# A change to a kernel

A Trainium2 kernel in Tile for eight cores. Each change is traced through the code before it is run; then its result is given, and at the end why.

## The inputs

From the reference program:

~~~python
kernel_name = 'mk_adaln_d1_jaxref_r4_1663d6'
~~~

The reference program's inputs, by name, type and shape, before any split over the cores:

~~~text
L0_attn_hidden_states: bfloat16 [2, 2048, 512]
L0_attn_in_proj_w: bfloat16 [2048, 512]
L0_attn_conv_w: bfloat16 [1024, 1, 4]
L0_attn_conv_b: bfloat16 [1024]
L0_attn_x_proj_w: bfloat16 [160, 1024]
L0_attn_dt_proj_w: bfloat16 [1024, 128]
L0_attn_dt_proj_b: bfloat16 [1024]
L0_attn_A_log: bfloat16 [1024, 16]
L0_attn_D: bfloat16 [1024]
L0_attn_out_proj_w: bfloat16 [512, 1024]
L0_ffn_factors: bfloat16 [8, 512, 512]
L0_ffn_bias: bfloat16 [512]
L0_c: bfloat16 [2, 512]
L0_wmod: bfloat16 [512, 3072]
~~~

## The kernel

This version passes the check below.

~~~python
from contextlib import ExitStack
import numpy as np
import concourse.bass as bass
from concourse import mybir
BF = mybir.dt.bfloat16
F32 = mybir.dt.float32
AF = mybir.ActivationFunctionType
ALU = mybir.AluOpType
GROUPS = [list(range(8))]
W8 = ("core_a", "core_b", "hbm")
P = 128
NST = 16
EPS = 1e-5
NCH = 4
TC = 512
H = 256
NG = NCH * NST
WARM = 5
def input_shard_spec():
    return {
        "L0_attn_hidden_states": ("core_a", None, None),
        "L0_attn_x_proj_w": (None, W8),
        "L0_attn_dt_proj_w": (W8, None),
        "L0_attn_dt_proj_b": (W8,),
        "L0_attn_A_log": (W8, None),
        "L0_attn_D": (W8,),
        "L0_attn_out_proj_w": (None, W8),
        "L0_ffn_factors": (None, W8, None),
        "L0_wmod": (None, W8),
    }
def kernel(tc, ins, outs):
    nc = tc.nc
    x = ins["L0_attn_hidden_states"]
    out = outs[0]
    table_np = np.zeros((8, 4), np.float32)
    for r in range(8):
        table_np[r, r // 4] = 1.0
        table_np[r, 2] = 0.0 if r % 4 == 0 else 1.0
    table_dram = nc.inline_tensor(table_np, name="core_table")
    with ExitStack() as es:
        const = es.enter_context(tc.sbuf_pool(name="const", bufs=1))
        work = es.enter_context(tc.sbuf_pool(name="work", bufs=2))
        small = es.enter_context(tc.sbuf_pool(name="small", bufs=4))
        bcp = es.enter_context(tc.sbuf_pool(name="bcp", bufs=2))
        scp = es.enter_context(tc.sbuf_pool(name="scp", bufs=3))
        psm = es.enter_context(tc.psum_pool(name="psm", bufs=3))
        psb = es.enter_context(tc.psum_pool(name="psb", bufs=2))
        psy = es.enter_context(tc.psum_pool(name="psy", bufs=1))
        es.enter_context(tc.manual_schedule())
        open_colls = []
        ncoll = [0]
        def exchange(dst, src, **word):
            while open_colls:
                yield
            open_colls.append(1)
            ncoll[0] += 1
            with tc.collective(replica_groups=GROUPS, shared_outs=[dst], sems=1, stream=f"x{ncoll[0] % 4}") as cc:
                yield
                (recv,) = cc.sems
                inc = cc.remote_dma_broadcast_einops(dst, src, remote_sem=recv, **word)
                cc.wait_inc(recv, inc, acquire=[dst])
            open_colls.pop()
            yield
        def gather(dst, src, pat="R p f -> S p R f"):
            return exchange(dst, src, repeat=pat)
        def a2a(dst, src, pat="R p S f -> S p R f"):
            return exchange(dst, src, rearrange=pat)
        def run(g):
            for _ in g:
                pass
        zero1 = const.tile([P, 1], F32, name="zero1")
        nc.vector.memset(zero1[:], 0.0)
        warm = const.tile([P, 1], F32, name="warm")
        nc.scalar.activation(warm[:], zero1[:], AF.Silu)
        ones = const.tile([P, P], F32, name="ones")
        nc.gpsimd.memset(ones[:], 1.0)
        ident = const.tile([P, P], BF, name="ident")
        nc.gpsimd.affine_select(out=ident[:], in_=ones[:], pattern=[[1, P]], base=0, channel_multiplier=-1,
                                compare_op=ALU.is_equal, fill=0.0)
        cmod = const.tile([8, P], BF, name="cmod")
        nc.scalar.dma_start(out=cmod[:], in_=ins["L0_c"][:, :].rearrange("b (k p) -> (b k) p", p=P))
        wmod = bcp.tile([P, 4, 384], BF, name="wmod", tag="Ct")
        nc.sync.dma_start(out=wmod[:], in_=ins["L0_wmod"][:, :].rearrange("(k p) n -> p k n", p=P))
        convb = const.tile([8, P], BF, name="convb")
        nc.scalar.dma_start(out=convb[:], in_=ins["L0_attn_conv_b"][:].rearrange("(k p) -> k p", p=P))
        convw = const.tile([P, 8, 4], BF, name="convw")
        nc.scalar.dma_start(out=convw[:], in_=ins["L0_attn_conv_w"][:, :, :].rearrange("(k p) o t -> p k (o t)", p=P))
        winh = [bcp.tile([P, 4, 512], BF, name=f"winh{i}", tag="Bt") for i in range(2)]
        w_in = ins["L0_attn_in_proj_w"]
        def load_wh(i):
            nc.sync.dma_start(out=winh[i // 2][:, 2 * (i % 2):2 * (i % 2) + 2, :],
                              in_=w_in[i * 256:(i + 1) * 256, :].rearrange("(e p) h -> p e h", p=P))
        load_wh(0)
        pid = nc.sync.partition_id()
        q = pid % 4
        win = bcp.tile([P, 512], BF, name="win", tag="Ct")
        xr = [const.tile([P, 512], BF, name=f"xr{c}") for c in range(NCH)]
        def load_x(c):
            nc.sync.dma_start(out=xr[c][:], in_=x[0, bass.ds(q * P + c * TC, P), :])
        xh = const.tile([P, 512], BF, name="xh")
        nc.vector.memset(xh[:], 0.0)
        x4 = x[0].rearrange("(c t) h -> c t h", c=NCH)
        t0 = (q * P + 509) % 512
        nc.sync.dma_start(out=xh[0:3, :], in_=x4[0, bass.ds(t0, 3), :])
        nc.sync.dma_start(out=xh[3:12, :], in_=x4[bass.ds((q + 3) // 4, 3), bass.ds(t0, 3), :])
        load_x(0)
        tab = const.tile([P, 4], F32, name="tab")
        nc.sync.dma_start(out=tab[:], in_=table_dram[bass.ds(pid, 1), :].rearrange("a b -> (a b)").partition_broadcast(P))
        for i in range(1, 4):
            load_wh(i)
        wxp0 = const.tile([P, P], BF, name="wxp0")
        nc.sync.dma_start(out=wxp0[:], in_=ins["L0_attn_x_proj_w"][0:P, :])
        wxp1 = const.tile([32, P], BF, name="wxp1")
        nc.sync.dma_start(out=wxp1[:], in_=ins["L0_attn_x_proj_w"][P:160, :])
        nc.sync.dma_start(out=win[:], in_=w_in[bass.ds(pid * P + 1024, P), :])
        load_x(1)
        dtw = const.tile([P, P], BF, name="dtw")
        nc.sync.dma_start(out=dtw[:], in_=ins["L0_attn_dt_proj_w"][:, :])
        dtb = const.tile([P, 1], BF, name="dtb")
        nc.sync.dma_start(out=dtb[:], in_=ins["L0_attn_dt_proj_b"][:].rearrange("(p o) -> p o", o=1))
        alog = const.tile([P, NST], BF, name="alog")
        nc.sync.dma_start(out=alog[:], in_=ins["L0_attn_A_log"][:, :])
        dvec = const.tile([P, 1], BF, name="dvec")
        nc.sync.dma_start(out=dvec[:], in_=ins["L0_attn_D"][:].rearrange("(p o) -> p o", o=1))
        load_x(2)
        load_x(3)
        wout = const.tile([P, 4, P], BF, name="wout")
        nc.sync.dma_start(out=wout[:], in_=ins["L0_attn_out_proj_w"][:, :].rearrange("(k p) e -> p k e", p=P))
        biasr = const.tile([1, 512], BF, name="biasr")
        nc.sync.dma_start(out=biasr[:], in_=ins["L0_ffn_bias"][:].rearrange("(o e) -> o e", o=1))
        epst = const.tile([P, 1], F32, name="epst")
        nc.gpsimd.memset(epst[:], EPS)
        nhalf = const.tile([P, 1], F32, name="nhalf")
        nc.gpsimd.memset(nhalf[:], -0.5)
        onesb = const.tile([16, P], BF, name="onesb")
        S = [const.tile([P, 4, 2, H + 2], BF, name=f"S{g}") for g in range(4)]
        for g in range(4):
            nc.gpsimd.memset(S[g][:, :, :, 0:1], 0.0)
        nc.gpsimd.memset(onesb[:], 1.0)
        def ln_stats(src, rows, on_pool):
            st = small.tile([P, 6], F32, name="st")
            nc.vector.bn_stats(st[:rows], src)
            mvt = small.tile([P, 2], F32, name="mvt")
            nc.vector.bn_aggr(mvt[:rows], st[:rows])
            rs = small.tile([P, 1], F32, name="rs")
            if on_pool:
                ve = small.tile([P, 1], F32, name="ve")
                nc.gpsimd.tensor_tensor(out=ve[:rows], in0=mvt[:rows, 1:2], in1=epst[:rows], op=ALU.add)
                nc.gpsimd.tensor_tensor(out=rs[:rows], in0=ve[:rows], in1=nhalf[:rows], op=ALU.pow)
            else:
                lv = small.tile([P, 1], F32, name="ve")
                nc.scalar.activation(lv[:rows], mvt[:rows, 1:2], AF.Ln, bias=epst[:rows])
                nc.scalar.activation(rs[:rows], lv[:rows], AF.Exp, scale=-0.5)
            return mvt, rs
        def normalize(src, rows, dst, st):
            nc.vector.tensor_scalar(out=dst, in0=src, scalar1=st[0][:rows, 0:1], scalar2=st[1][:rows],
                                    op0=ALU.subtract, op1=ALU.mult)
        WT = [const.tile([P, 8, 512], BF, name=f"WT{a}") for a in range(2)]
        wt_my = work.tile([P, 512], BF, name="wt_my", tag="xn0", bufs=1)
        mods = const.tile([P, 6], F32, name="mods")
        modall = const.tile([P, 8, 6], F32, name="modall")
        gmod = gather(modall[:], mods[:])
        next(gmod)
        def transpose_w(src, pool_, tag):
            tp = pool_.tile([P, 512], BF, name="tpw", tag=tag)
            for k in range(4):
                nc.tensor.transpose(tp[:, k * P:(k + 1) * P], src[:, k * P:(k + 1) * P], ident[:])
            return tp
        def make_wt(e):
            tp = transpose_w(winh[e // 4][:, e % 4, :], psy, "yp")
            if e % 2:
                nc.scalar.activation(WT[0][:, e, :], tp[:], AF.Copy)
            else:
                nc.vector.tensor_copy(WT[0][:, e, :], tp[:])
        ctp = psm.tile([P, 8], BF, name="ctp", tag="mm")
        nc.tensor.transpose(ctp[:], cmod[:], ident[0:8, 0:8])
        csil = const.tile([P, 8], BF, name="csil")
        nc.scalar.activation(csil[:], ctp[:], AF.Silu)
        cbp = psm.tile([P, 8], BF, name="cbp", tag="mm")
        nc.tensor.transpose(cbp[:], convb[:], ident[0:8, 0:8])
        cbt = const.tile([P, 8], F32, name="cbt")
        nc.vector.tensor_copy(cbt[:], cbp[:])
        modp = psm.tile([P, 3, 2], F32, name="modp", tag="mm")
        for j in range(3):
            for k in range(4):
                nc.tensor.matmul(modp[:, j, :], lhsT=wmod[:, k, j * P:(j + 1) * P],
                                 rhs=csil[:, k::4], start=(k == 0), stop=(k == 3))
        nc.vector.tensor_copy(mods[:], modp[:].rearrange("p j b -> p (j b)"))
        run(gmod)
        make_wt(0)
        make_wt(1)
        xn0 = work.tile([P, 512], BF, name="xn0", bufs=1, tag="xn1")
        mv0 = const.tile([P, 2, 2], F32, name="mv0")
        for i, src in enumerate((xh, xr[0])):
            st = small.tile([P, 6], F32, name="st")
            nc.vector.bn_stats(st[:], src[:])
            if i == 1:
                make_wt(2)
            nc.vector.bn_aggr(mv0[:, i, :], st[:])
        ve0 = const.tile([P, 2], F32, name="ve0")
        nc.gpsimd.tensor_tensor(out=ve0[:], in0=mv0[:, :, 1], in1=epst[:].to_broadcast([P, 2]), op=ALU.add)
        rs0 = const.tile([P, 2], F32, name="rs0")
        nc.gpsimd.tensor_tensor(out=rs0[:], in0=ve0[:], in1=nhalf[:].to_broadcast([P, 2]), op=ALU.pow)
        make_wt(3)
        convwf = const.tile([P, 32], F32, name="convwf")
        nc.vector.tensor_copy(convwf[:], convw[:].rearrange("p k t -> p (k t)"))
        cdiag = work.tile([P, 32, P], BF, name="cdiag", tag="OR", bufs=1)
        def conv_diag(i):
            if i % 4 < 2:
                nc.vector.tensor_scalar(out=cdiag[:, i, :], in0=ident[:], scalar1=convwf[:, i:i + 1], scalar2=None, op0=ALU.mult)
            elif i % 4 == 2:
                nc.scalar.activation(cdiag[:, i, :], ident[:], AF.Copy, scale=convwf[:, i:i + 1])
            else:
                nc.gpsimd.tensor_tensor(out=cdiag[:, i, :], in0=ident[:], in1=convwf[:, i:i + 1].to_broadcast([P, P]), op=ALU.mult)
        for i in range(4):
            conv_diag(i)
        make_wt(4)
        normalize(xr[0][:], P, xn0[:], (mv0[:, 1, :], rs0[:, 1:2]))
        normalize(xh[:], P, xh[:], (mv0[:, 0, :], rs0[:, 0:1]))
        tx = psm.tile([P, 4, P], BF, name="tx", tag="mm")
        for k in range(4):
            nc.tensor.transpose(tx[:, k, :], xn0[:, k * P:(k + 1) * P], ident[:])
        th = psm.tile([P, 4, 12], BF, name="th", tag="po", bufs=1)
        for k in range(4):
            nc.tensor.transpose(th[:, k, :], xh[0:12, k * P:(k + 1) * P], ident[0:12, 0:12])
        XPT = const.tile([P, 8, 160], BF, name="XPT")
        xp_my = const.tile([P, 160], BF, name="xp_my")
        mv3 = modall[:].rearrange("p r (j b) -> p (r j) b", b=2)
        mtmp = const.tile([P, 24], F32, name="mtmp")
        nc.vector.tensor_scalar(out=mtmp[:], in0=mv3[:, :, 0], scalar1=tab[:, 0:1], scalar2=None, op0=ALU.mult)
        m = const.tile([P, 24], F32, name="m")
        nc.vector.scalar_tensor_tensor(out=m[:], in0=mv3[:, :, 1], scalar=tab[:, 1:2], in1=mtmp[:], op0=ALU.mult, op1=ALU.add)
        ca1 = const.tile([P, 4], F32, name="ca1")
        nc.vector.tensor_scalar(out=ca1[:], in0=m[:, 4:8], scalar1=1.0, scalar2=None, op0=ALU.add)
        sa, sb = m[:, 0:4], m[:, 12:16]
        w = P + 3
        hTs = {(0,): const.tile([P, 4, 1, w], BF, name="hT0"),
               (1,): const.tile([P, 4, 1, w], BF, name="hT1"),
               (2, 3): const.tile([P, 4, 2, w], BF, name="hT2")}
        thv = th[:].rearrange("p k (c f) -> p k c f", f=3)
        def modulate(eng_scalar, dst, src, k):
            if eng_scalar:
                nc.scalar.activation(dst, src, AF.Identity, scale=ca1[:, k:k + 1], bias=sa[:, k:k + 1])
            else:
                nc.vector.tensor_scalar(out=dst, in0=src, scalar1=ca1[:, k:k + 1], scalar2=sa[:, k:k + 1], op0=ALU.mult, op1=ALU.add)
        h0 = hTs[(0,)]
        for k in range(4):
            modulate(k % 2, h0[:, k, 0, 3:w], tx[:, k, :], k)
            modulate(not k % 2, h0[:, k, :, 0:3], thv[:, k, 0:1, :], k)
        nc.vector.tensor_scalar(out=h0[:, :, 0, 0:3], in0=h0[:, :, 0, 0:3], scalar1=tab[:, 2:3], scalar2=None, op0=ALU.mult)
        pwarm = psy.tile([P, TC], F32, name="pwarm", tag="yp")
        for _ in range(WARM):
            nc.tensor.matmul(pwarm[:], lhsT=ident[:], rhs=xr[0][:], start=True, stop=True)
        UA, GA, DL, BC = [None] * NCH, [None] * NCH, [None] * NCH, [None] * NCH
        def deint(ap):
            return ap.rearrange("p t (j two) -> p t two j", two=2)
        def par_out(ap):
            return ap.rearrange("p t (two j) -> p t two j", two=2)
        def inproj(chs, e, ):
            nt = len(chs)
            pp = psm.tile([P, nt, w], F32, name="ph", tag="mm")
            for k in range(4):
                nc.tensor.matmul(pp[:], lhsT=WT[0][:, e, k * P:(k + 1) * P], rhs=hTs[chs][:, k, :, :], start=(k == 0), stop=(k == 3))
            return pp
        def evac_h(chs, e, pp, dve):
            hp = work.tile([P, len(chs), w], BF, name=f"hp{len(chs)}", bufs=3)
            if dve:
                nc.vector.tensor_copy(hp[:], pp[:])
            else:
                nc.scalar.activation(hp[:], pp[:], AF.Copy)
            return hp
        def conv(chs, e, hp, pool_, tag):
            pc = pool_.tile([P, len(chs), P], F32, name="pc", tag=tag)
            for t in range(4):
                nc.tensor.matmul(pc[:], lhsT=cdiag[:, e * 4 + t, :], rhs=hp[:, :, t:t + P], start=(t == 0), stop=(t == 3))
            return pc
        def evac_u(u, e, pc, silu):
            nc.scalar.activation(par_out(u[:, e]), deint(pc[:]), AF.Silu if silu else AF.Identity, bias=cbt[:, e:e + 1])
        def gate(chs, e):
            pp = psm.tile([P, len(chs), P], F32, name="pg", tag="mm")
            for k in range(4):
                nc.tensor.matmul(pp[:], lhsT=WT[1][:, e, k * P:(k + 1) * P], rhs=hTs[chs][:, k, :, 3:w], start=(k == 0), stop=(k == 3))
            return pp
        def evac_g(gt, e, pp, silu):
            nc.scalar.activation(par_out(gt[:, e]), deint(pp[:]), AF.Silu if silu else AF.Copy)
        def send_tile(nt, name):
            return work.tile([P, 8, nt, P], BF, name=name, tag=f"ugs{nt}", bufs=2)
        def recv_tile(nt, name):
            return const.tile([P, 8, nt, P], BF, name=name)
        def fl(t):
            return t[:].rearrange("p r t f -> p r (t f)")
        def xproj(chs, u):
            nt = len(chs)
            dl = work.tile([P, nt * P], BF, name="dl", bufs=1)
            bc = work.tile([32, nt * P], BF, name="bc", bufs=1)
            pd = psm.tile([P, nt, P], F32, name="pd", tag="mm")
            for e in range(8):
                nc.tensor.matmul(pd[:], lhsT=XPT[:, e, 0:P], rhs=u[:, e], start=(e == 0), stop=(e == 7))
            pb = psm.tile([32, nt, P], F32, name="pb", tag="mm")
            for e in range(8):
                nc.tensor.matmul(pb[:], lhsT=XPT[:, e, P:160], rhs=u[:, e], start=(e == 0), stop=(e == 7))
            yield
            nc.scalar.activation(dl[:], pd[:].rearrange("p t f -> p (t f)"), AF.Copy)
            nc.scalar.activation(bc[:], pb[:].rearrange("p t f -> p (t f)"), AF.Copy)
            yield dl, bc
        def send_dl_bc(chs, dl, bc):
            nt = len(chs)
            DLt = recv_tile(nt, f"DL{chs[0]}")
            yield from gather(fl(DLt), dl[:])
            BCd = nc.dram_tensor(f"BC{chs[0]}", [32, nt * 2, 8, 64], BF)
            yield from gather(BCd[:, :, :, :], bc[:].rearrange("p (t j) -> p t j", j=64), "R p t j -> S p t R j")
            for t, c in enumerate(chs):
                DL[c] = DLt[:, :, t, :]
                BC[c] = BCd[:, 2 * t:2 * t + 2, :, :].rearrange("n t r j -> n t (r j)")
        def send_u(chs, u):
            Ut = recv_tile(len(chs), f"U{chs[0]}")
            yield from a2a(fl(Ut), fl(u))
            for t, c in enumerate(chs):
                UA[c] = Ut[:, :, t, :]
        def send_g(chs, gt):
            Gt = recv_tile(len(chs), f"G{chs[0]}")
            yield from a2a(fl(Gt), fl(gt))
            for t, c in enumerate(chs):
                GA[c] = Gt[:, :, t, :]
        def front_now(chs, u, raw, side):
            pps, pcs = {}, {}
            for e in range(2):
                pps[e] = inproj(chs, e)
            for e in range(9):
                if e < 8:
                    hp = evac_h(chs, e, pps.pop(e), raw or e % 2 == 0)
                    if e < 6:
                        pps[e + 2] = inproj(chs, e + 2)
                    side(e)
                    pcs[e] = conv(chs, e, hp, psb, "pb2")
                if e > 0:
                    pc = pcs.pop(e - 1)
                    evac_u(u, e - 1, pc, True)
        c0, c1 = (0,), (1,)
        sts, xns = {}, {}
        gG = gather(WT[1][:], wt_my[:])
        gX = gather(XPT[:], xp_my[:])
        def ln_late(c, e):
            if e == 0:
                sts[c] = ln_stats(xr[c][:], P, True)
            else:
                xns[c] = work.tile([P, 512], BF, name=f"xn{c}", tag=f"xn{c % 2}", bufs=1)
                normalize(xr[c][:], P, xns[c][:], sts[c])
        def side0(e):
            if e < 7:
                for i in range(4 * e + 4, 4 * e + 8):
                    conv_diag(i)
            if e < 3:
                make_wt(5 + e)
            if e == 3:
                side0.tpx = psy.tile([P, 160], BF, name="tpx", tag="yp")
                nc.tensor.transpose(side0.tpx[:, 0:P], wxp0[:], ident[:])
                nc.tensor.transpose(side0.tpx[:, P:160], wxp1[:], ident[0:32, 0:32])
            if e == 5:
                nc.vector.tensor_copy(xp_my[:], side0.tpx[:])
                run(gX)
                next(gG)
                side0.tp = transpose_w(win, psy, "yp")
            if e == 7:
                nc.vector.tensor_copy(wt_my[:], side0.tp[:])
                run(gG)
        u0 = send_tile(1, "u0")
        next(gX)
        front_now(c0, u0, False, side0)
        ln_late(1, 0)
        ln_late(1, 1)
        xg = xproj(c0, u0)
        next(xg)
        dl, bc = next(xg)
        run(send_dl_bc(c0, dl, bc))
        run(send_u(c0, u0))
        tx1 = psm.tile([P, 4, P], BF, name="tx", tag="mm")
        for k in range(4):
            nc.tensor.transpose(tx1[:, k, :], xns[1][:, k * P:(k + 1) * P], ident[:])
        modulate(0, hTs[c1][:, 0, :, 0:3], thv[:, 0, 1:2, :], 0)
        for k in range(4):
            if k:
                modulate(0, hTs[c1][:, k, :, 0:3], thv[:, k, 1:2, :], k)
            modulate(1, hTs[c1][:, k, 0, 3:w], tx1[:, k, :], k)
        nc.vector.tensor_scalar(out=m[:, 16:20], in0=m[:, 16:20], scalar1=1.0, scalar2=None, op0=ALU.add)
        cb1 = m[:, 16:20]
        gvs = {}
        for nm, i0 in (("ga", 8), ("gb", 20)):
            g_ = m[:, i0:i0 + 4]
            sg = const.tile([P, 4], F32, name=nm + "s")
            nc.vector.tensor_scalar(out=sg[:], in0=g_, scalar1=0.0, scalar2=2.0, op0=ALU.is_ge, op1=ALU.mult)
            ab = const.tile([P, 4], F32, name=nm + "a")
            nc.vector.scalar_tensor_tensor(out=ab[:], in0=g_, scalar=-1.0, in1=g_, op0=ALU.mult, op1=ALU.max)
            nc.vector.tensor_scalar(out=ab[:], in0=ab[:], scalar1=0.25, scalar2=None, op0=ALU.max)
            gv = const.tile([P, 4], F32, name=nm + "v")
            nc.vector.scalar_tensor_tensor(out=gv[:], in0=sg[:], scalar=-1.0, in1=ab[:], op0=ALU.add, op1=ALU.mult)
            gvs[nm] = gv
        aneg = const.tile([P, NST], F32, name="aneg")
        tp = psm.tile([P, P], BF, name="tpd", tag="mm")
        nc.tensor.transpose(tp[:], dtw[:], ident[:])
        dtwt = const.tile([P, P], BF, name="dtwt")
        nc.vector.tensor_copy(dtwt[:], tp[:])
        dtbf = const.tile([P, 1], F32, name="dtbf")
        nc.vector.tensor_copy(dtbf[:], dtb[:])
        dvf = const.tile([P, 1], F32, name="dvf")
        nc.vector.tensor_copy(dvf[:], dvec[:])
        ddiag = const.tile([P, P], BF, name="ddiag")
        nc.vector.tensor_scalar(out=ddiag[:], in0=ident[:], scalar1=dvf[:], scalar2=None, op0=ALU.mult)
        def pview(ap):
            return ap.rearrange("p r (t j) -> p t r j", t=2)
        chunk = [dict() for _ in range(NCH)]
        def prep(c):
            d = chunk[c]
            U = pview(UA[c])
            DLv = pview(DL[c])
            dt = work.tile([P, 2, TC], F32, name="dt")
            e1 = work.tile([P, 2, TC], F32, name="e1", bufs=1)
            for par in range(2):
                pd = psm.tile([P, TC], F32, name="pdt", tag="mm")
                nc.tensor.matmul(pd[:], lhsT=dtwt[:], rhs=DLv[:, par], start=True, stop=True)
                yield
                nc.scalar.activation(e1[:, par, :], pd[:], AF.Abs, bias=dtbf[:])
                if c > 0:
                    nc.scalar.activation(dt[:, par, :], pd[:], AF.Relu, bias=dtbf[:])
                else:
                    nc.vector.tensor_scalar(out=dt[:, par, :], in0=pd[:], scalar1=dtbf[:], scalar2=0.0, op0=ALU.add, op1=ALU.max)
            yield
            if c > 0:
                nc.scalar.activation(e1[:], e1[:], AF.Exp, scale=-1.0)
                nc.scalar.activation(e1[:], e1[:], AF.Ln, bias=1.0)
                yield
                yield
                nc.vector.tensor_tensor(out=dt[:], in0=dt[:], in1=e1[:], op=ALU.add)
            else:
                for par in range(2):
                    nc.scalar.activation(e1[:, par, :], e1[:, par, :], AF.Exp, scale=-1.0)
                    nc.scalar.activation(e1[:, par, :], e1[:, par, :], AF.Ln, bias=1.0)
                    nc.vector.tensor_tensor(out=dt[:, par, :], in0=dt[:, par, :], in1=e1[:, par, :], op=ALU.add)
            dts = work.tile([P, TC], F32, name="dts")
            nc.vector.tensor_tensor(out=dts[:], in0=dt[:, 0, :], in1=dt[:, 1, :], op=ALU.add)
            dtu = work.tile([P, 2, TC], BF, name="dtu")
            nc.vector.tensor_tensor(out=dtu[:].rearrange("p t (r j) -> p t r j", j=64), in0=dt[:].rearrange("p t (r j) -> p t r j", j=64), in1=U, op=ALU.mult)
            d.update(dt=dt, dts=dts, dtu=dtu, U=U)
            yield
        def side1(e):
            if e in (0, 1):
                ln_late(e + 2, 0)
            if e in (2, 3):
                ln_late(e, 1)
            if e >= 5:
                next(pg0)
        u1 = send_tile(1, "u1")
        pg0 = prep(0)
        front_now(c1, u1, True, side1)
        nc.scalar.preload_act_table_set("natural_log_exp_and_others")
        nc.scalar.activation(aneg[:], alog[:], AF.Exp)
        nc.vector.tensor_scalar(out=aneg[:], in0=aneg[:], scalar1=-1.0, scalar2=None, op0=ALU.mult)
        run(pg0)
        xg1 = xproj(c1, u1)
        next(xg1)
        for k in range(4):
            modulate(0, hTs[(2, 3)][:, k, :, 0:3], thv[:, k, 2:4, :], k)
        def prep_q0(c):
            d = chunk[c]
            bs = small.tile([16, TC], BF, name="bs", bufs=1)
            nc.sync.dma_start(out=bs[:], in_=BC[c][0:16, 0, :])
            cs = small.tile([16, TC], BF, name="cs", bufs=1)
            nc.sync.dma_start(out=cs[:], in_=BC[c][16:32, 0, :])
            yield
            bcm = small.tile([16, TC], BF, name="bcm", bufs=1)
            nc.vector.tensor_tensor(out=bcm[:], in0=bs[:], in1=cs[:], op=ALU.mult)
            pq = psm.tile([P, TC], F32, name="pq", tag="mm")
            nc.tensor.matmul(pq[:], lhsT=onesb[:], rhs=bcm[:], start=True, stop=True)
            yield
            q0 = work.tile([P, TC], BF, name="q0")
            nc.vector.tensor_tensor(out=q0[:], in0=pq[:], in1=d["dtu"][:, 0, :], op=ALU.mult)
            d["q0"] = q0
            yield
        def silu_run(*tiles):
            for t_ in tiles:
                f = t_[:].rearrange("p e t f -> p (e t f)")
                nc.scalar.activation(f, f, AF.Silu)
            nc.scalar.preload_act_table_set("natural_log_exp_and_others")
        def front(chs):
            nt = len(chs)
            hT = hTs[chs]
            prev = None
            for k in range(5):
                cur = None
                if k < 4:
                    cur = psm.tile([P, nt, P], BF, name="tph", tag="mm")
                    for t, c in enumerate(chs):
                        nc.tensor.transpose(cur[:, t, :], xns[c][:, k * P:(k + 1) * P], ident[:])
                if k > 0:
                    modulate(1, hT[:, k - 1, :, 3:w], prev[:], k - 1)
                prev = cur
                yield
            u = send_tile(nt, f"u{chs[0]}")
            pps, hps, pcs = {}, {}, {}
            for e in range(10):
                if 1 <= e <= 8:
                    hps[e - 1] = evac_h(chs, e - 1, pps.pop(e - 1), False)
                if e >= 3:
                    evac_u(u, e - 3, pcs.pop(e - 3), False)
                if e < 8:
                    pps[e] = inproj(chs, e)
                if e >= 2:
                    pcs[e - 2] = conv(chs, e - 2, hps.pop(e - 2), psm, "mm")
                yield
            evac_u(u, 7, pcs.pop(7), False)
            yield
            silu_run(u)
            yield
            xg = xproj(chs, u)
            next(xg)
            yield
            dl, bc = next(xg)
            yield
            yield from send_dl_bc(chs, dl, bc)
            yield from send_u(chs, u)
        def send1():
            dl, bc = next(xg1)
            yield
            yield from send_dl_bc(c1, dl, bc)
            yield from send_u(c1, u1)
        def gates01():
            for e in range(8):
                gate01(e)
                yield
            silu_run(graw)
            yield
            yield from send_g((0, 1), graw)
        def gate_raw(gchs, gt):
            prev = None
            for e in range(9):
                cur = gate(gchs, e) if e < 8 else None
                if e > 0:
                    evac_g(gt, e - 1, prev, False)
                prev = cur
                yield
        def gates(gchs):
            gt = send_tile(len(gchs), f"g{gchs[0]}")
            yield from gate_raw(gchs, gt)
            silu_run(gt)
            yield
            yield from send_g(gchs, gt)
        wts = {}
        def out_prep():
            tp = psm.tile([P, 512], BF, name="tpo", tag="mm")
            for k in range(4):
                nc.tensor.transpose(tp[:, k * P:(k + 1) * P], wout[:, k, :], ident[:])
            yield
            wo_my = work.tile([P, 512], BF, name="wo_my", tag="xn0", bufs=1)
            nc.scalar.activation(wo_my[:], tp[:], AF.Copy)
            WOF = const.tile([P, 12, 512], BF, name="WOF")
            WO, WF = WOF[:, 0:8], WOF[:, 8:12]
            yield from gather(WO, wo_my[:])
            wts.update(WO=WO, WF=WF)
            def gate_row(nm):
                gv = gvs[nm]
                rp = psm.tile([P, 512], F32, name="rp", tag="mm")
                for k in range(4):
                    dg = work.tile([P, P], F32, name="dg")
                    nc.scalar.activation(dg[:], ident[:], AF.Copy, scale=gv[:, k:k + 1])
                    nc.tensor.matmul(rp[:, k * P:(k + 1) * P], lhsT=ones[:], rhs=dg[:], start=True, stop=True)
                yield
                row = work.tile([P, 512], BF, name=nm + "row", bufs=1)
                nc.scalar.activation(row[:], rp[:], AF.Copy)
                yield row
            for row in gate_row("ga"):
                yield
            for e in range(8):
                nc.gpsimd.tensor_tensor(out=WO[:, e, :], in0=WO[:, e, :], in1=row[:], op=ALU.mult)
                yield
            fac = work.tile([64, 8, 512], BF, name="fac", tag="OR", bufs=1)
            nc.sync.dma_start(out=fac[:], in_=ins["L0_ffn_factors"][:, :, :].rearrange("r p e -> p r e"))
            for row in gate_row("gb"):
                yield
            pf = psm.tile([64, 512], F32, name="pf", tag="mm")
            for r in range(8):
                nc.tensor.matmul(pf[:], lhsT=ident[0:64, 0:64], rhs=fac[:, r, :], start=(r == 0), stop=(r == 7))
            yield
            wf_my = work.tile([64, 512], BF, name="wf_my", tag="xn0", bufs=1)
            nc.scalar.activation(wf_my[:], pf[:], AF.Copy, scale=float(8 ** -0.5))
            WFd = nc.dram_tensor("WFd", [8, 64, 512], BF)
            yield from gather(WFd[:, :, :], wf_my[:], "R p f -> S R p f")
            yield
            nc.sync.dma_start(out=WF, in_=WFd[:, :, :].rearrange("(k t) p e -> (t p) k e", t=2))
            yield
            br = const.tile([1, 512], BF, name="br")
            nc.vector.tensor_tensor(out=br[:], in0=biasr[:], in1=row[0:1, :], op=ALU.mult)
            for k in range(4):
                nc.gpsimd.tensor_tensor(out=WF[:, k, :], in0=WF[:, k, :], in1=row[:], op=ALU.mult)
                yield
            wts.update(br=br)
        def send_y(c):
            YR = work.tile([P, 8, P], BF, name="YR")
            chunk[c]["YR"] = YR
            yield from a2a(YR[:], chunk[c]["ys"][:])
        def out_phase(c):
            YR = chunk[c]["YR"]
            po = psm.tile([P, 512], F32, name="po", tag="po", bufs=1)
            nc.tensor.matmul(po[:], lhsT=ident[:], rhs=xr[c][:], start=True, stop=False)
            for e in range(8):
                nc.tensor.matmul(po[:], lhsT=YR[:, e, :], rhs=wts["WO"][:, e, :], start=False, stop=(e == 7))
            yield
            mvt, rs = ln_stats(po[:], P, True)
            yield
            nm = small.tile([P, 1], F32, name="nm")
            nc.vector.scalar_tensor_tensor(out=nm[:], in0=mvt[:, 0:1], scalar=-1.0, in1=rs[:], op0=ALU.mult, op1=ALU.mult)
            yield
            xn2 = work.tile([P, 512], BF, name="xn2", bufs=1)
            nc.scalar.activation(xn2[:], po[:], AF.Identity, scale=rs[:], bias=nm[:])
            yield
            h2 = work.tile([P, 4, P], BF, name="h2", bufs=1)
            tp = psm.tile([P, 4, P], BF, name="tp2", tag="mm")
            for k in range(4):
                nc.tensor.transpose(tp[:, k, :], xn2[:, k * P:(k + 1) * P], ident[:])
            yield
            for k in range(4):
                nc.scalar.activation(h2[:, k, :], tp[:, k, :], AF.Identity, scale=cb1[:, k:k + 1], bias=sb[:, k:k + 1])
            yield
            nc.tensor.matmul(po[:], lhsT=onesb[0:1, :], rhs=wts["br"][:], start=False, stop=False, skip_group_check=True)
            for k in range(4):
                nc.tensor.matmul(po[:], lhsT=h2[:, k, :], rhs=wts["WF"][:, k, :], start=False, stop=(k == 3), skip_group_check=True)
            yield
            ot = work.tile([P, 512], BF, name="ot", bufs=1)
            nc.scalar.activation(ot[:], po[:], AF.Copy)
            OR = work.tile([P, 8, 512], BF, name="OR", tag="OR", bufs=1)
            yield from gather(OR[:], ot[:])
            yield
            for b in range(2):
                nc.sync.dma_start(out=out[b, c * TC:(c + 1) * TC, :].rearrange("(q p) h -> p q h", p=P), in_=OR[:, 4 * b:4 * b + 4, :])
            yield
        graw = send_tile(2, "g01")
        def gate01(e):
            pp = psm.tile([P, 2, P], F32, name="pg", tag="mm")
            for t, chs in enumerate((c0, c1)):
                for k in range(4):
                    nc.tensor.matmul(pp[:, t, :], lhsT=WT[1][:, e, k * P:(k + 1) * P], rhs=hTs[chs][:, k, 0, 3:w], start=(k == 0), stop=(k == 3))
            nc.scalar.activation(par_out(graw[:, e]), deint(pp[:]), AF.Copy)
        Bts, Cts, As, Bs, Zs, yps = {}, {}, {}, {}, {}, {}
        def load_b(k):
            if 2 * k < NG:
                c, n = divmod(2 * k, NST)
                Bts[k] = bcp.tile([P, 2, 2, TC], BF, name="Bt", tag="Bt")
                nc.sync.dma_start(out=Bts[k][:], in_=BC[c][n:n + 2].partition_broadcast(P))
        def load_c(k):
            if 2 * k < NG:
                c, n = divmod(2 * k, NST)
                Cts[k] = bcp.tile([P, 2, 2, TC], BF, name="Ct", tag="Ct")
                nc.sync.dma_start(out=Cts[k][:], in_=BC[c][16 + n:18 + n].partition_broadcast(P))
        def exps(g):
            if g >= NG:
                return
            c, n = divmod(g, NST)
            d = chunk[c]
            a01 = scp.tile([P, 2, TC], BF, name="a01", bufs=4)
            nc.scalar.activation(a01[:], d["dt"][:], AF.Exp, scale=aneg[:, n:n + 1])
            a2 = scp.tile([P, TC], F32, name="a2")
            nc.scalar.activation(a2[:], d["dts"][:], AF.Exp, scale=aneg[:, n:n + 1])
            As[g] = (a01, a2)
        def input_b(g):
            if g >= NG:
                return
            c, n = divmod(g, NST)
            b = scp.tile([P, 2, TC], BF, name="b")
            nc.vector.tensor_tensor(out=b[:], in0=chunk[c]["dtu"][:], in1=Bts[g // 2][:, g % 2], op=ALU.mult)
            Bs[g] = b
        def input_p(g):
            if g >= NG:
                return
            b = Bs[g]
            pr = scp.tile([P, TC], BF, name="pr", bufs=2)
            nc.vector.tensor_tensor(out=pr[:], in0=As[g][0][:, 1, :], in1=b[:, 0, :], op=ALU.mult)
            pb2 = psb.tile([P, TC], F32, name="pb2")
            nc.tensor.matmul(pb2[:], lhsT=ident[:], rhs=b[:, 1, :], start=True, stop=False)
            nc.tensor.matmul(pb2[:], lhsT=ident[:], rhs=pr[:], start=False, stop=True)
            Bs[g] = pb2
        def scan(g):
            c, n = divmod(g, NST)
            s = S[n // 4]
            a2 = As[g][1]
            pb2 = Bs.pop(g)
            for bb in range(2):
                sl = slice(bb * H, (bb + 1) * H)
                nc.vector.tensor_tensor_scan(out=s[:, n % 4, bb, 1:H + 1], data0=a2[:, sl], data1=pb2[:, sl],
                                             initial=s[:, n % 4, bb, 0:1], op0=ALU.mult, op1=ALU.add)
        def outputs(g):
            c, n = divmod(g, NST)
            s = S[n // 4]
            a01 = As.pop(g)[0]
            z = scp.tile([P, 2, TC], BF, name="z", bufs=4)
            Ct = Cts[g // 2]
            nc.gpsimd.tensor_tensor(out=z[:, 1, :].rearrange("p (b h) -> p b h", b=2), in0=s[:, n % 4, :, 1:H + 1],
                                    in1=Ct[:, g % 2, 1, :].rearrange("p (b h) -> p b h", b=2), op=ALU.mult)
            w_ = scp.tile([P, 2, H], BF, name="w")
            nc.vector.tensor_tensor(out=w_[:], in0=a01[:, 0, :].rearrange("p (b h) -> p b h", b=2), in1=s[:, n % 4, :, 0:H], op=ALU.mult)
            nc.gpsimd.tensor_tensor(out=z[:, 0, :], in0=w_[:].rearrange("p b h -> p (b h)"), in1=Ct[:, g % 2, 0, :], op=ALU.mult)
            if n % 4 == 3 and c < NCH - 1:
                nc.gpsimd.tensor_copy(s[:, :, :, 0:1], s[:, :, :, H:H + 1])
            Zs[g] = z
        def accumulate(g):
            if g < 0 or g >= NG:
                return
            c, n = divmod(g, NST)
            d = chunk[c]
            if n == 0:
                yps[c] = psy.tile([P, 2, TC], F32, name="yp")
                for par in range(2):
                    nc.tensor.matmul(yps[c][:, par, :], lhsT=ddiag[:], rhs=d["U"][:, par], start=True, stop=False)
                nc.tensor.matmul(yps[c][:, 0, :], lhsT=ident[:], rhs=d["q0"][:], start=False, stop=False)
            z = Zs.pop(g)
            for par in (1, 0):
                nc.tensor.matmul(yps[c][:, par, :], lhsT=ident[:], rhs=z[:, par, :], start=False, stop=(n == NST - 1))
        def finish_y(c):
            ys = work.tile([P, 8, P], BF, name="ys", bufs=1)
            nc.vector.tensor_tensor(out=ys[:].rearrange("p r (j t) -> p t r j", t=2), in0=yps[c][:].rearrange("p t (r j) -> p t r j", j=64), in1=pview(GA[c]), op=ALU.mult)
            chunk[c]["ys"] = ys
        LAG = 3
        tasks = []
        TASKS = [
            (0, 1, lambda: prep_q0(0)),
            (0, 2, send1),
            (0, 2, gates01),
            (3, lambda g: 1 if g < 16 else 2, lambda: front((2, 3))),
            (8, 1, lambda: prep(1)),
            (12, 1, lambda: prep_q0(1)),
            (18, 1, out_prep),
            (19, 1, lambda: send_y(0)),
            (24, 1, lambda: prep(2)),
            (26, 1, lambda: gates((2, 3))),
            (29, 1, lambda: prep_q0(2)),
            (35, 1, lambda: send_y(1)),
            (36, 1, lambda: out_phase(0)),
            (40, 1, lambda: prep(3)),
            (45, 1, lambda: prep_q0(3)),
            (48, 1, lambda: out_phase(1)),
            (51, 1, lambda: send_y(2)),
            (55, 2, lambda: out_phase(2)),
        ]
        load_b(0)
        load_c(0)
        load_b(1)
        load_c(1)
        exps(0)
        exps(1)
        input_b(0)
        input_p(0)
        for g in range(NG):
            for start, rate, make in TASKS:
                if start == g:
                    tasks.append((rate, make()))
            exps(g + 2)
            input_b(g + 1)
            if g % 2 == 0:
                load_b(g // 2 + 2)
            scan(g)
            input_p(g + 1)
            outputs(g)
            if g % 2 == 1:
                load_c(g // 2 + 2)
            accumulate(g - LAG)
            if g % NST == LAG - 1 and g > NST:
                finish_y(g // NST - 1)
            for t in list(tasks):
                for _ in range(t[0](g) if callable(t[0]) else t[0]):
                    if next(t[1], "end") == "end":
                        tasks.remove(t)
                        break
        for t in tasks:
            run(t[1])
        for g in range(NG - LAG, NG):
            accumulate(g)
        finish_y(NCH - 1)
        run(send_y(NCH - 1))
        run(out_phase(NCH - 1))
~~~

## The check

Each version is built for the chip and then run in the instruction-level simulator with its race detector on. The run must end, and the outputs must be finite and agree with the reference within bounds. A version can fail by a data race, a semaphore race, a deadlock, NaN or inf, wrong values, a read of memory that it has not written, or a refusal by the build. The simulator fills memory that was never written with NaN and refuses most reads of bytes that still belong to an earlier tile. Tile gives a tile its slot at its first write; tiles of one tag take their slots in the order in which the code first writes them, while other ready work may be reordered; a deadlock over slots is found when the kernel is built. The race detector takes semaphore waits and drains, with what follows from them, as order. Queue order serves between TensorE's matmuls and transposes, except in the row-tile case below; on another engine it does not order a compute instruction's write after an earlier compute instruction's read, whatever the distance. It also counts as data races, when nothing orders them, two engines on one PSUM bank and 32-partition quadrant, reads included; two matmuls from different row tiles of one tiling mode into one bank and quadrant; and two Pool instructions in which different Q7 cores both read or both write the same 16 partitions, the cores being counted from each operand's start partition. A wait on an engine's compute instruction covers its earlier compute instructions. Most reads of SBUF or PSUM bytes last written under another tensor's name are refused, padding included.

## Change 1, to the kernel above

~~~diff
--- before.py
+++ after.py
@@ -133,9 +133,11 @@
         nhalf = const.tile([P, 1], F32, name="nhalf")
         nc.gpsimd.memset(nhalf[:], -0.5)
         onesb = const.tile([16, P], BF, name="onesb")
-        S = [const.tile([P, 4, 2, H + 2], BF, name=f"S{g}") for g in range(4)]
-        for g in range(4):
+        S = [const.tile([P, 4, 2, H + 2], BF, name=f"S{g}") for g in range(2)]
+        for g in range(2):
             nc.gpsimd.memset(S[g][:, :, :, 0:1], 0.0)
+        carry = const.tile([P, NST, 2, 1], BF, name="carry")
+        nc.gpsimd.memset(carry[:], 0.0)
         nc.gpsimd.memset(onesb[:], 1.0)
         def ln_stats(src, rows, on_pool):
             st = small.tile([P, 6], F32, name="st")
@@ -418,16 +420,17 @@
             for par in range(2):
                 pd = psm.tile([P, TC], F32, name="pdt", tag="mm")
                 nc.tensor.matmul(pd[:], lhsT=dtwt[:], rhs=DLv[:, par], start=True, stop=True)
-                yield
                 nc.scalar.activation(e1[:, par, :], pd[:], AF.Abs, bias=dtbf[:])
                 if c > 0:
                     nc.scalar.activation(dt[:, par, :], pd[:], AF.Relu, bias=dtbf[:])
                 else:
                     nc.vector.tensor_scalar(out=dt[:, par, :], in0=pd[:], scalar1=dtbf[:], scalar2=0.0, op0=ALU.add, op1=ALU.max)
-            yield
+                yield
             if c > 0:
                 nc.scalar.activation(e1[:], e1[:], AF.Exp, scale=-1.0)
+                yield
                 nc.scalar.activation(e1[:], e1[:], AF.Ln, bias=1.0)
+                yield
                 yield
                 yield
                 nc.vector.tensor_tensor(out=dt[:], in0=dt[:], in1=e1[:], op=ALU.add)
@@ -467,13 +470,16 @@
             cs = small.tile([16, TC], BF, name="cs", bufs=1)
             nc.sync.dma_start(out=cs[:], in_=BC[c][16:32, 0, :])
             yield
+            yield
             bcm = small.tile([16, TC], BF, name="bcm", bufs=1)
-            nc.vector.tensor_tensor(out=bcm[:], in0=bs[:], in1=cs[:], op=ALU.mult)
+            nc.gpsimd.tensor_tensor(out=bcm[:], in0=bs[:], in1=cs[:], op=ALU.mult)
             pq = psm.tile([P, TC], F32, name="pq", tag="mm")
+            yield
             nc.tensor.matmul(pq[:], lhsT=onesb[:], rhs=bcm[:], start=True, stop=True)
-            yield
             q0 = work.tile([P, TC], BF, name="q0")
-            nc.vector.tensor_tensor(out=q0[:], in0=pq[:], in1=d["dtu"][:, 0, :], op=ALU.mult)
+            nc.scalar.activation(q0[:], pq[:], AF.Copy)
+            yield
+            nc.gpsimd.tensor_tensor(out=q0[:], in0=q0[:], in1=d["dtu"][:, 0, :], op=ALU.mult)
             d["q0"] = q0
             yield
         def silu_run(*tiles):
@@ -509,10 +515,12 @@
                 yield
             evac_u(u, 7, pcs.pop(7), False)
             yield
-            silu_run(u)
+            silu_run(graw, u)
+            graw_done.append(1)
             yield
             xg = xproj(chs, u)
             next(xg)
+            yield
             yield
             dl, bc = next(xg)
             yield
@@ -527,8 +535,8 @@
             for e in range(8):
                 gate01(e)
                 yield
-            silu_run(graw)
-            yield
+            while not graw_done:
+                yield
             yield from send_g((0, 1), graw)
         def gate_raw(gchs, gt):
             prev = None
@@ -604,14 +612,17 @@
             for e in range(8):
                 nc.tensor.matmul(po[:], lhsT=YR[:, e, :], rhs=wts["WO"][:, e, :], start=False, stop=(e == 7))
             yield
+            yield
             mvt, rs = ln_stats(po[:], P, True)
-            yield
             nm = small.tile([P, 1], F32, name="nm")
-            nc.vector.scalar_tensor_tensor(out=nm[:], in0=mvt[:, 0:1], scalar=-1.0, in1=rs[:], op0=ALU.mult, op1=ALU.mult)
+            nc.gpsimd.tensor_tensor(out=nm[:], in0=mvt[:, 0:1], in1=rs[:], op=ALU.mult)
+            nc.gpsimd.tensor_tensor(out=nm[:], in0=zero1[:], in1=nm[:], op=ALU.subtract)
+            yield
             yield
             xn2 = work.tile([P, 512], BF, name="xn2", bufs=1)
             nc.scalar.activation(xn2[:], po[:], AF.Identity, scale=rs[:], bias=nm[:])
             yield
+            yield
             h2 = work.tile([P, 4, P], BF, name="h2", bufs=1)
             tp = psm.tile([P, 4, P], BF, name="tp2", tag="mm")
             for k in range(4):
@@ -626,13 +637,14 @@
             yield
             ot = work.tile([P, 512], BF, name="ot", bufs=1)
             nc.scalar.activation(ot[:], po[:], AF.Copy)
-            OR = work.tile([P, 8, 512], BF, name="OR", tag="OR", bufs=1)
-            yield from gather(OR[:], ot[:])
+            OD = nc.dram_tensor(f"O{c}", [8, P, 512], BF)
+            yield from gather(OD[:, :, :], ot[:], "R p f -> S R p f")
             yield
             for b in range(2):
-                nc.sync.dma_start(out=out[b, c * TC:(c + 1) * TC, :].rearrange("(q p) h -> p q h", p=P), in_=OR[:, 4 * b:4 * b + 4, :])
+                nc.sync.dma_start(out=out[b, c * TC:(c + 1) * TC, :].rearrange("(q p) h -> q p h", p=P), in_=OD[4 * b:4 * b + 4])
             yield
         graw = send_tile(2, "g01")
+        graw_done = []
         def gate01(e):
             pp = psm.tile([P, 2, P], F32, name="pg", tag="mm")
             for t, chs in enumerate((c0, c1)):
@@ -655,9 +667,9 @@
                 return
             c, n = divmod(g, NST)
             d = chunk[c]
-            a01 = scp.tile([P, 2, TC], BF, name="a01", bufs=4)
+            a01 = scp.tile([P, 2, TC], BF, name="a01", bufs=5)
             nc.scalar.activation(a01[:], d["dt"][:], AF.Exp, scale=aneg[:, n:n + 1])
-            a2 = scp.tile([P, TC], F32, name="a2")
+            a2 = scp.tile([P, TC], F32, name="a2", bufs=4)
             nc.scalar.activation(a2[:], d["dts"][:], AF.Exp, scale=aneg[:, n:n + 1])
             As[g] = (a01, a2)
         def input_b(g):
@@ -679,7 +691,7 @@
             Bs[g] = pb2
         def scan(g):
             c, n = divmod(g, NST)
-            s = S[n // 4]
+            s = S[n // 4 % 2]
             a2 = As[g][1]
             pb2 = Bs.pop(g)
             for bb in range(2):
@@ -688,7 +700,7 @@
                                              initial=s[:, n % 4, bb, 0:1], op0=ALU.mult, op1=ALU.add)
         def outputs(g):
             c, n = divmod(g, NST)
-            s = S[n // 4]
+            s = S[n // 4 % 2]
             a01 = As.pop(g)[0]
             z = scp.tile([P, 2, TC], BF, name="z", bufs=4)
             Ct = Cts[g // 2]
@@ -698,7 +710,10 @@
             nc.vector.tensor_tensor(out=w_[:], in0=a01[:, 0, :].rearrange("p (b h) -> p b h", b=2), in1=s[:, n % 4, :, 0:H], op=ALU.mult)
             nc.gpsimd.tensor_tensor(out=z[:, 0, :], in0=w_[:].rearrange("p b h -> p (b h)"), in1=Ct[:, g % 2, 0, :], op=ALU.mult)
             if n % 4 == 3 and c < NCH - 1:
-                nc.gpsimd.tensor_copy(s[:, :, :, 0:1], s[:, :, :, H:H + 1])
+                nc.gpsimd.tensor_copy(carry[:, n - 3:n + 1], s[:, :, :, H:H + 1])
+            if g % 4 == 1 and 4 <= g + 3 < NG:
+                k = (g + 3) // 4 % 4
+                nc.gpsimd.tensor_copy(S[k % 2][:, :, :, 0:1], carry[:, 4 * k:4 * k + 4])
             Zs[g] = z
         def accumulate(g):
             if g < 0 or g >= NG:
@@ -720,49 +735,51 @@
         LAG = 3
         tasks = []
         TASKS = [
-            (0, 1, lambda: prep_q0(0)),
+            (0, 2, lambda: prep_q0(0)),
             (0, 2, send1),
-            (0, 2, gates01),
-            (3, lambda g: 1 if g < 16 else 2, lambda: front((2, 3))),
-            (8, 1, lambda: prep(1)),
+            (1, lambda g: 2 if g < 4 or g > 14 else 1, lambda: front((2, 3))),
+            (3, lambda g: 1 if g < 12 else 2, gates01),
+            (4, 1, lambda: prep(1)),
             (12, 1, lambda: prep_q0(1)),
             (18, 1, out_prep),
-            (19, 1, lambda: send_y(0)),
-            (24, 1, lambda: prep(2)),
-            (26, 1, lambda: gates((2, 3))),
-            (29, 1, lambda: prep_q0(2)),
-            (35, 1, lambda: send_y(1)),
-            (36, 1, lambda: out_phase(0)),
-            (40, 1, lambda: prep(3)),
-            (45, 1, lambda: prep_q0(3)),
+            (20, 1, lambda: send_y(0)),
+            (21, 1, lambda: prep(2)),
+            (24, 1, lambda: gates((2, 3))),
+            (28, 1, lambda: prep_q0(2)),
+            (36, 1, lambda: send_y(1)),
+            (36, 1, lambda: prep(3)),
+            (38, 1, lambda: out_phase(0)),
+            (44, 1, lambda: prep_q0(3)),
             (48, 1, lambda: out_phase(1)),
-            (51, 1, lambda: send_y(2)),
-            (55, 2, lambda: out_phase(2)),
+            (52, 1, lambda: send_y(2)),
+            (56, 1, lambda: out_phase(2)),
         ]
         load_b(0)
         load_c(0)
         load_b(1)
         load_c(1)
-        exps(0)
-        exps(1)
-        input_b(0)
-        input_p(0)
+        for g in range(3):
+            exps(g)
+        for g in range(2):
+            input_b(g)
+            input_p(g)
+        load_b(2)
         for g in range(NG):
             for start, rate, make in TASKS:
                 if start == g:
                     tasks.append((rate, make()))
-            exps(g + 2)
-            input_b(g + 1)
-            if g % 2 == 0:
-                load_b(g // 2 + 2)
+            exps(g + 3)
+            input_b(g + 2)
+            if g % 2 == 1:
+                load_b((g + 1) // 2 + 2)
             scan(g)
-            input_p(g + 1)
+            input_p(g + 2)
             outputs(g)
             if g % 2 == 1:
                 load_c(g // 2 + 2)
+            if g % NST == LAG and g > NST:
+                finish_y(g // NST - 1)
             accumulate(g - LAG)
-            if g % NST == LAG - 1 and g > NST:
-                finish_y(g // NST - 1)
             for t in list(tasks):
                 for _ in range(t[0](g) if callable(t[0]) else t[0]):
                     if next(t[1], "end") == "end":
~~~

### Trace

1. The diff, hunk by hunk.
- S goes from four tiles to two, and a `carry` tile [P,16,2,1] is added and zeroed.
- `prep`: matmul and evacuation share one step, and yields move.
- `prep_q0`: the products move to Pool, ACT evacuates `pq`, and yields move.
- `front`: `silu_run(graw, u)`, `graw_done`, and one more yield before the `xproj` evacuation.
- `gates01` polls `graw_done`.
- `out_phase`: `nm` goes to Pool, there are three more yields, and the result goes through DRAM `O{c}` instead of the `OR` tile.
- `a01` gets 5 slots and `a2` gets 4.
- `scan` and `outputs` index S by `n // 4 % 2`, with a save and a restore of column 0.
- TASKS is retimed. Exps run three ahead and inputs two ahead, `load_b` moves, and `finish_y` moves to just before `accumulate`.

2. Does halving S lose the carried state? Group m covers g=4m..4m+3 in S[m%2]. The restore runs at g=4m+1 with k=(m+1)%4 into S[k%2].
- At g=1, k=1: S[1] takes zeros from `carry[:, 4:8]`.
- At g=5, k=2: S[0] is rewritten. Its last user, group 0, ended at g=3, and its save was emitted there.
- At g=13, k=0: S[0] takes `carry[:, 0:4]`, saved at g=3. Group 2 left S[0] at g=11, and chunk 1 begins at 16.
- At g=61, `g + 3 < NG` is false.

Both sides of each copy are [P,4,2,1]. Column H is saved before the next scans of that tile are emitted, so Tile sees the accesses in the right order. The carry is sound.

3. Are the prefetched tiles within their slots?
- `exps(g+3)` leaves a01 g..g+3 open: 4 of 5. a2 likewise uses 4 of 4; a2(g-1) was read by scan(g-1).
- pb2: two are open before the loop. `scan(g)` reads one before `input_p(g + 2)` writes the next, so 2 of 2.
- Bt: input_b(0) and input_b(1) both precede `load_b(2)`, so slot 0 is spent. At g=1, input_b(3) is the last read of Bt 1, then load_b(3) comes. At g=3, input_b(5) precedes load_b(4).
- z stays at 4 of 4, and b(g+1) is consumed a trip before b(g+2) is written.

4. Are the producers emitted in time?
- `send1` at rate 2 takes 8 nexts, g=0..3, and UA[1] is set at g=3. `prep(1)` first reads it at g=4 and makes seven yields, so dtu exists at g=10. exps(16) comes at g=13.
- `front` makes 2, 4, 6 nexts by g=1, 2, 3, then one per trip up to g=14 and two per trip after that. Next 17, the silu, falls at g=14. UA[2] is set at g=19, and `prep(2)` starts at 21, done at 27, before exps(32) at 29.
- `prep(3)` runs 36..42, before exps(48) at 45.
- load_b(16) comes at g=27, after BC[2] is set.
- q0 is set at g=2, 16, 32 and 48. The accumulations that need it come at 3, 19, 35 and 51.

5. Can `gates01` poll for ever, or can the silu meet an unwritten `graw`? The eight gate01 calls run g=3..10, before g=14. `graw_done.append(1)` runs at g=14, and `send_g` completes by g=15. finish_y(0) reads GA[0] at g=19, before accumulate(16) reopens `yp`. `send_y(0)` starts at 20, when `ys` exists; the same offset holds at 35/36 and 51/52. For tag ugs2, graw goes out by g=15, and the third tile comes at 24.

6. Is tag "mm", with three slots, ever over-filled?
- `front` holds pps[e] and pcs[e-2] between trips: two. gate01, `pdt` and `pq` now open and close within one step, one after another: three at most. A free slot serves each, provided any free slot may be taken.
- At g=15, pd and pb are held and `pq` is third.
- At g=31, the gate tile and `rp` are held. The new gate tile makes three, the old one is evacuated, and then `pq` makes three again.
- In `side1`, pps 6 and 7 plus `pdt` make three at e=5.

7. Is "po", with one slot, free at each `out_phase`? The new body evacuates it in next 10 (`nc.scalar.activation(ot[:], po[:], AF.Copy)`). Phase 0 runs from 38, so ot comes at 47, and phase 1 opens at 48. Phase 1 would reach ot at 57, but phase 2 opens at `(56, 1, ...)`. So the po(2) matmul at g=56 stands before the release of po(1). Is this a cycle? Phase 1's last matmuls are next 9, at g=56, ahead of phase 2 in the task list. On TensorE, ACT's ot(1) waits only on those. Ahead of it ACT has exps(60), whose slots are freed by outputs(55) and scan(56). scan(56) used pb2 written at g=54. No ACT or DVE instruction before ot(1) needs a TensorE instruction behind po(2). The engine waits form no cycle: TensorE stalls until ot(1) lands. This would deadlock only if the builder required one global program order; the check states that other ready work may move.

8. `br` and WF: out_prep writes WF at 38..41 and sets `br` at g=42, and phase 0 uses them at 46. Collectives: out_prep's WFd exchange holds 34..35, gates((2,3)) then waits and finishes, and `send_y(1)` follows at 36. One is open at a time.

9. New operands. Pool reads SBUF only: bs, cs, q0, dtu, mvt, rs, zero1, nm, carry and S. `pq` in PSUM is read by ACT, so the Trainium skill's PSUM page, which bars GpSimd from PSUM, is kept. All Pool starts are at partition 0. `nm` = 0 − mean·rs, the same value as before. q0 gains one bf16 rounding, which is small.

10. The DRAM result: gather "R p f -> S R p f" fills [8,P,512]. `OD[4 * b:4 * b + 4]` is [4,P,512], matching "q p h". Row q*128+p takes rank 4b+q, as before. `acquire=[dst]` orders the DMA. prep(0) now does Exp and Ln before the preload; the skill's ScalarE page says a load is normally placed before each activation that needs one.

11. Weighing. Space shrinks: two S tiles give back 8256 bytes, against 64 + 2048 + 2048. The riskiest access is the po(2) write at g=56. It is closed by `ot` of phase 1 depending, on TensorE, only on matmuls already emitted. A residual deadlock risk stays with how the builder treats that inversion. The forecast is a pass.

Verdict before the run: it passes the check (chance of passing: 72 in 100).

### Result

The version passed the check.

## Why change 1 passed

A near version deadlocked:

~~~text
concourse.bass_interp.DeadlockException: Deadlock detected!
Tile pg_998 (needed by I-999, InstMatmult from kernel.py::654) is waiting for a slot of tag 'mm' of pool 'psm' (bufs=3); all of that tag's slots are held by pc_993, pdt_959, ph_988.
Tile z_1072 (needed by I-1073, InstTensorTensor from kernel.py::709) is waiting for a slot of tag 'z' (without tag= or offset=, a tile's tag is its name) of pool 'scp' (bufs=4); all of that tag's slots are held by z_1025, z_887, z_933, z_976.
[cut]
~~~

From that version to this one:

~~~diff
--- before.py
+++ after.py
@@ -421,5 +421,4 @@
                 pd = psm.tile([P, TC], F32, name="pdt", tag="mm")
                 nc.tensor.matmul(pd[:], lhsT=dtwt[:], rhs=DLv[:, par], start=True, stop=True)
-                yield
                 nc.scalar.activation(e1[:, par, :], pd[:], AF.Abs, bias=dtbf[:])
                 if c > 0:
@@ -427,5 +426,5 @@
                 else:
                     nc.vector.tensor_scalar(out=dt[:, par, :], in0=pd[:], scalar1=dtbf[:], scalar2=0.0, op0=ALU.add, op1=ALU.max)
-            yield
+                yield
             if c > 0:
                 nc.scalar.activation(e1[:], e1[:], AF.Exp, scale=-1.0)
@@ -478,5 +477,4 @@
             yield
             nc.tensor.matmul(pq[:], lhsT=onesb[:], rhs=bcm[:], start=True, stop=True)
-            yield
             q0 = work.tile([P, TC], BF, name="q0")
             nc.scalar.activation(q0[:], pq[:], AF.Copy)
~~~

The weakest place is tag `mm` of pool `psm`, which has three slots. `front` leaves two tiles open between trips, a `ph` and a `pc`. `prep` now writes `pdt`, reads it with `Abs` and `Relu`, and only then yields, so `pdt` is gone when the next trip's `gate01` opens `pg`.

In the near version the `yield` stood between the `pdt` matmul and its evacuation. Its message says `pg_998` waits for a slot of `mm`, all held by `pc_993`, `pdt_959` and `ph_988`. By the task list this is likely g=5: `prep(1)` wrote `pdt` at g=4, and `front` then opened `ph` and `pc`. `gates01` runs before `prep`, so the ACT reads that would free `pdt` stand behind `gate01`'s own Copy of `pg`, which waits for the matmul that has no slot. Under `tc.manual_schedule()` ACT issues its instructions in the order written, and the slot rule is Tile's.

The `z_1072` line is likely a consequence: the `accumulate` matmuls that release z tiles stand behind `pg` on TensorE. With evacuation in the same step the count is `ph`, `pc` and one short-lived tile: three. The last hunk closes `pq` within one step in the same way; the message does not name `pq`. The build found that deadlock, so no program reached a chip.

The trace in hindsight. Step 6 decided it: "`gate01`, `pdt` and `pq` now open and close within one step", three tiles at most. That is the very point on which the near version broke, recounted as `ph`, `pc` and `pdt` against `pg`.

One count in step 1 is false: `out_phase` does not gain "three more yields". The diff adds three and removes the one after `ln_stats`, so it gains two; step 7's "next 10" for `ot` is right. 

Two closings rested on a guess about the builder: step 6's "provided any free slot may be taken", and step 7's doubt about "one global program order" for `po`. At g=56 phase 2 asks for the one `po` slot, and `ot` of phase 1 comes at g=57. The pass settles both for this build. It says nothing about the chip.

To carry over. When a retimed task generator holds a PSUM tile across a yield, count the tag's open tiles at every task in the trip, in task-list order, and check that the reader that frees a slot is not queued behind an instruction that waits for it.
